# A change to a kernel

A Trainium2 kernel in Tile for eight cores. Each change is traced through the code before it is run; then its result is given, and at the end why.

## The inputs

From the reference program:

~~~python
kernel_name = 'mk_xattn_ffn_d1_seqx_r2_0ca223'
~~~

The reference program's inputs, by name, type and shape, before any split over the cores:

~~~text
x: bfloat16 [4, 1024, 1024]
ctx_1024: bfloat16 [4, 1024, 512]
L0_xattn_in_proj_w: bfloat16 [1024, 512]
L0_xattn_conv_w: bfloat16 [1024, 4]
L0_xattn_conv_b: bfloat16 [1024]
L0_xattn_x_proj_w: bfloat16 [64, 1024]
L0_xattn_dt_proj_w: bfloat16 [1024, 32]
L0_xattn_dt_proj_b: bfloat16 [1024]
L0_xattn_A_log: bfloat16 [1024, 16]
L0_xattn_D: bfloat16 [1024]
L0_ffn_W_base: bfloat16 [1024, 1024]
L0_ffn_b_base: bfloat16 [1024]
L0_ffn_W_router: bfloat16 [8, 1024]
L0_ffn_A_w: bfloat16 [8, 8, 1024]
L0_ffn_B_w: bfloat16 [8, 1024, 8]
~~~

## The kernel

This version passes the check below. Parts that the changes do not touch are left out, as marked.

~~~python
from contextlib import ExitStack
from concourse import mybir, bass
from concourse.libnrt import PhysicalAddress, get_dma_mask_from_physical, logical_to_physical_core_id
AF = mybir.ActivationFunctionType
ALU = mybir.AluOpType
ET = mybir.EngineType
bf = mybir.dt.bfloat16
f32 = mybir.dt.float32
CHUNKS = [512, 256, 256]
STARTS = [0, 512, 768]
L = 1024
P = 128
def input_shard_spec():
    b = ("core_a", "core_b")
    return {
        "x": (b, None, None),
        "ctx_1024": (b, None, None),
        "L0_xattn_in_proj_w": ("hbm", None),
        "L0_xattn_conv_w": ("hbm", None),
        "L0_xattn_conv_b": ("hbm",),
        "L0_xattn_x_proj_w": (None, "hbm"),
        "L0_xattn_dt_proj_w": ("hbm", None),
# ... lines 23 to 26 left out
def kernel(tc, ins, outs):
    with ExitStack() as ctx:
        _body(ctx, tc, ins, outs)
def _body(ctx, tc, ins, outs):
# ... lines 31 to 33 left out
    NCH = len(CHUNKS)
    TM = max(CHUNKS)
# ... lines 36 to 45 left out
    p2 = ctx.enter_context(tc.sbuf_pool(name="p2", bufs=2))
    psd = ctx.enter_context(tc.psum_pool(name="psd", bufs=2))
    psy = ctx.enter_context(tc.psum_pool(name="psy", bufs=2))
    psm = ctx.enter_context(tc.psum_pool(name="psm", bufs=2))
    def mm(out, lhsT, rhs, start, stop):
        nc.tensor.matmul(out, lhsT=lhsT, rhs=rhs, start=start, stop=stop, skip_group_check=True)
    wz = ph.tile([P, 512], bf, name="wz", tag="h")
    nc.vector.memset(wz[:], 0.0)
    wact = cst.tile([P, 2], f32, name="wact")
    nc.vector.memset(wact[:], 0.0)
    def pe_warm(n):
        wp = psm.tile([P, 512], f32, name="wp", tag="m")
        for _ in range(n):
            mm(wp[:], wz[:, 0:P], wz[:], True, True)
    def pe_dummy(n):
        wp = psm.tile([P, 512], f32, name="wd", tag="m")
        for _ in range(n):
            mm(wp[:, 0:256], wz[:, 0:P], wz[:, 0:256], True, True)
    def act_table(func):
        nc.scalar.activation(out=wact[:, 1:2], in_=wact[:, 0:1], func=func)
    ident = cst.tile([P, P], bf, name="ident")
# ... lines 67 to 69 left out
    ones = cst.tile([P, P], bf, name="ones")
    nc.vector.memset(ones[:], 1.0 / 1024.0)
    mhalf = cst.tile([P, 1], f32, name="mhalf")
    nc.vector.memset(mhalf[:], -0.5)
    al16 = cst.tile([P, 4, 16], bf, name="al16")
    nc.scalar.dma_start(out=al16[:], in_=ins["L0_xattn_A_log"][:, :].rearrange("(j p) n -> p j n", p=P))
    ipn = ph.tile([P, 4, 512], bf, name="ipn", tag="h")
    nc.sync.dma_start(out=ipn[:], in_=ins["L0_xattn_in_proj_w"][:, :].rearrange("(j p) d -> p j d", p=P))
    ctxT = pw.tile([P, 8, L], bf, name="ctxT", tag="wt")
    ctxn = [ph.tile([P, 4, 512], bf, name="ctxn0", tag="h"), ctxT[:, 4:6, :].rearrange("p a (b c) -> p (a b) c", c=512)]
    def ctx_load(g, n=1):
        nc.sync.dma_start(out=ctxn[g // 2][:, (g % 2) * 2:(g % 2) * 2 + 2 * n, :],
                          in_=ins["ctx_1024"][0, g * 256:(g + n) * 256, :].rearrange("(j p) d -> p j d", p=P))
    ctx_load(0)
    cw16 = cst.tile([P, 4, 4], bf, name="cw16")
    nc.sync.dma_start(out=cw16[:], in_=ins["L0_xattn_conv_w"][:, :].rearrange("(j p) k -> p j k", p=P))
    ctx_load(1)
    Bw = cst.tile([66, 1024], bf, name="Bw")
    dl = cst.tile([P, 4, L], bf, name="dl")
    cbd, half = dl[:, 2, 512:1024].rearrange("p (j e) -> p j e", e=P), dl[:, 3, 512:768]
    nc.vector.memset(half, 0.5)
    cb16 = cst.tile([P, 4], bf, name="cb16")
    nc.sync.dma_start(out=cb16[:], in_=ins["L0_xattn_conv_b"][:].rearrange("(j p) -> p j", p=P))
    xpn = p2.tile([64, 512], bf, name="xpn", tag="ot")
    nc.sync.dma_start(out=xpn[:], in_=ins["L0_xattn_x_proj_w"][:, :])
    dtn = cst.tile([P, 4, 32], bf, name="dtn")
    nc.sync.dma_start(out=dtn[:], in_=ins["L0_xattn_dt_proj_w"][:, :].rearrange("(j p) r -> p j r", p=P))
    db16 = cst.tile([P, 4], bf, name="db16")
    nc.sync.dma_start(out=db16[:], in_=ins["L0_xattn_dt_proj_b"][:].rearrange("(j p) -> p j", p=P))
    D16 = cst.tile([P, 4], bf, name="D16")
    nc.sync.dma_start(out=D16[:], in_=ins["L0_xattn_D"][:].rearrange("(j p) -> p j", p=P))
    sz = cst.tile([P, 4, L], bf, name="sz")
# ... lines 102 to 104 left out
    ZR = P * 2048
    ZMAP = [0, 0, 0, 0, 0, 1, 2, 3]
    zer = ctxT[:, 6:8, :].rearrange("p a b -> p (a b)")
    def z_clear():
        nc.gpsimd.memset(zer, 0.0)
    zreg = [nc.dram_tensor(f"zt{i}", [ZR + 2048], bf) for i in range(4)]
    zts = [zreg[k] for k in ZMAP]
    cds = nc.dram_tensor("cds", [16, L], bf)
    def zfill(i):
        nc.sync.dma_start(out=zreg[i][0:ZR].rearrange("(p f) -> p f", p=P), in_=zer)
    xnat = cst.tile([P, 4, 1024], bf, name="xnat")
    blk = 0
    blkof = {}
    for c in range(NCH):
        nb = CHUNKS[c] // 256
        for k in range(nb):
            blkof[(c, k)] = blk
            blk += 1
    def xnat_load(c, k):
        r0 = STARTS[c] + k * 128
        rows = bass.ds(hs * (CHUNKS[c] // 2) + r0, 128)
        b = blkof[(c, k)]
        nc.sync.dma_start(out=xnat[:, b, 0:512], in_=x[0, rows, bass.ds(hs * 512, 512)])
        nc.sync.dma_start(out=xnat[:, b, 512:1024], in_=x[0, rows, bass.ds(hn * 512, 512)])
    cbf = cst.tile([P, 4], f32, name="cbf")
    dbf = cst.tile([P, 4], f32, name="dbf")
    def casts():
        nc.vector.tensor_copy(out=cbf[:], in_=cb16[:])
        nc.vector.tensor_copy(out=dbf[:], in_=db16[:])
    Af = cst.tile([P, 4, 16], f32, name="Af")
    def a_prep():
        nc.scalar.activation(out=Af[:], in_=al16[:], func=AF.Exp)
        nc.vector.tensor_scalar(out=Af[:], in0=Af[:], scalar1=-1.0, scalar2=None, op0=ALU.mult)
    def evac(eng, out, in_):
        if eng == "A":
            nc.scalar.activation(out=out, in_=in_, func=AF.Copy)
        else:
            nc.vector.tensor_copy(out=out, in_=in_)
    nc.vector.tensor_scalar(out=cw16[:], in0=cw16[:], scalar1=0.5, scalar2=None, op0=ALU.mult)
    cdg = cst.tile([P, 16, P], bf, name="cdg")
# ... lines 145 to 148 left out
    Ddg = cst.tile([P, 4, P], bf, name="Ddg")
    nc.gpsimd.affine_select(out=Ddg[:], in_=D16[:].unsqueeze(2).to_broadcast([P, 4, P]),
                            pattern=[[0, 4], [1, P]], compare_op=ALU.is_equal, fill=0.0, base=0, channel_multiplier=-1)
    ipT = cst.tile([P, 4, 512], bf, name="ipT")
    def ip_tr():
        pts = [psm.tile([P, 512], bf, name="pti", tag="m") for _ in range(2)] + [psy.tile([P, 512], bf, name="pti", tag="y") for _ in range(2)]
        for dk in range(4):
            for j in range(4):
                nc.tensor.transpose(pts[dk][:, j * P:(j + 1) * P], ipn[:, j, dk * P:(dk + 1) * P], ident[:])
            evac("A" if dk % 2 else "D", ipT[:, dk, :], pts[dk][:])
    def ctx_tr(g, e0, e1, pool=psm, tag="m"):
        for d2 in range(2):
            pt = pool.tile([P, 2, 2, P], bf, name="pt2", tag=tag)
            for d in range(2):
                dk = d2 * 2 + d
                for j in range(2):
                    nc.tensor.transpose(pt[:, d, j, :], ctxn[g // 2][:, (g % 2) * 2 + j, dk * P:(dk + 1) * P], ident[:])
            evac(e1 if d2 else e0, ctxT[:, d2 * 2:d2 * 2 + 2, g * 256:(g + 1) * 256], pt[:].rearrange("p d j t -> p d (j t)"))
    xpT = cst.tile([P, 4, 64], bf, name="xpT")
    dtT = cst.tile([32, 512], bf, name="dtT")
    def small_tr():
        pt = psm.tile([P, 4, 64], bf, name="pt3", tag="m")
        for j in range(4):
            nc.tensor.transpose(pt[:, j, :], xpn[:, j * P:(j + 1) * P], ident[0:64, 0:64])
        evac("A", xpT[:], pt[:])
        pt = psm.tile([32, 512], bf, name="pt4", tag="m")
        for j in range(4):
            nc.tensor.transpose(pt[:, j * P:(j + 1) * P], dtn[:, j, :], ident[:])
        evac("A", dtT[:], pt[:])
    zst = cst.tile([P, 4, 2, 6], f32, name="zst")
    zmv = cst.tile([P, 4, 2], f32, name="zmv")
    zrs = cst.tile([P, 4], f32, name="zrs")
    znb = cst.tile([P, 4], f32, name="znb")
    def z_stats(js):
        for j in js:
            for k in range(2):
                nc.vector.bn_stats(out=zst[:, j, k, :], in_=sz[:, j, k * 512:(k + 1) * 512])
            nc.vector.bn_aggr(out=zmv[:, j, :], in_=zst[:, j, :, :])
    def z_fin():
        nc.vector.tensor_scalar(out=zrs[:], in0=zmv[:, :, 1], scalar1=1e-5, scalar2=None, op0=ALU.add)
        nc.gpsimd.tensor_tensor(out=zrs[:], in0=zrs[:], in1=mhalf[:, 0:1].to_broadcast([P, 4]), op=ALU.pow)
    def z_fin2():
        nc.vector.scalar_tensor_tensor(out=znb[:], in0=zmv[:, :, 0], scalar=-1.0, in1=zrs[:], op0=ALU.mult, op1=ALU.mult)
    def z_silu(js):
        for j in js:
            nc.scalar.activation(out=sz[:, j, :], in_=sz[:, j, :], func=AF.Silu, scale=zrs[:, j:j + 1], bias=znb[:, j:j + 1])
    xdr = cst.tile([64, L], bf, name="xdr")
    ya = [cst.tile([P, 4, CHUNKS[c] // 2], bf, name=f"ya{c}") for c in range(NCH)]
    gat = nc.dram_tensor("gat", [4, L, 1024], bf)
    WTH = {}
    def wt_alloc():
        WTH["w"] = WT = pw.tile([P, 8, 1098], bf, name="WT", tag="wt")
        nc.gpsimd.memset(WT[:, :, 1096:1097], -1.0 / 1024.0)
        nc.gpsimd.memset(WT[:, :, 1097:1098], 1.0 / 1024.0)
    CSb = cst.tile([P, 72], f32, name="CSb")
    nsend = 2 * sum(c // 256 for c in CHUNKS)
# ... lines 205 to 210 left out
    def dest(arm, peer):
        me = arm.logical % 8
        dphys = logical_to_physical_core_id(arm.logical - me + peer, arm.node_id_4 & 1, trn_type="TRN2")
        dpa = PhysicalAddress.from_phys(dphys)
        return dict(pid=dpa.pnc, routing_id=dpa.rid, dma_engine_mask=get_dma_mask_from_physical(arm.pa.phys, dphys))
    S = [dict() for _ in range(NCH)]
    u = cst.tile([P, 4, L], bf, name="u")
    xT = cst.tile([P, 8, 512], bf, name="xT")
    XI, XD, DU, DG = {}, {}, {}, {}
    def fe_alloc(g):
        XI[g] = xin = ph.tile([P, 4, 515], bf, name="xin", tag="h")
        if g == 0:
            nc.gpsimd.memset(xin[:, :, 0:3], 0.0)
        else:
            nc.gpsimd.tensor_copy(out=xin[:, :, 0:3], in_=halo[:])
    HL = cst.tile([P, 4, 16], bf, name="HL")
    HL0 = cst.tile([P, 16], bf, name="HL0")
    halo = cst.tile([P, 4, 3], bf, name="halo")
    def fe_in(g, o, N, ets, engs):
        c0 = g * 512
        for et in ets:
            pi = psm.tile([P, N], f32, name="pi", tag="m")
            for dk in range(4):
                mm(pi[:], ipT[:, dk, et * P:(et + 1) * P], ctxT[:, dk, c0 + o:c0 + o + N], dk == 0, dk == 3)
            evac(engs[et % 2], XI[g][:, et, 3 + o:3 + o + N], pi[:])
    IN = {}
    def fe_in0(hf, q, pool, tag, eng=None):
        o = hf * 256
        t = pool.tile([P, 2, 256], f32, name="pi0", tag=tag)
        for e in range(2):
            et = q * 2 + e
            for dk in range(4):
                mm(t[:, e, :], ipT[:, dk, et * P:(et + 1) * P], ctxT[:, dk, o:o + 256], dk == 0 and e == 0, False)
        IN[hf, q] = t
        if eng:
            fe_in0e(hf, q, eng)
    def fe_in0e(hf, q, eng):
        o = hf * 256
        evac(eng, XI[0][:, q * 2:q * 2 + 2, 3 + o:259 + o], IN[hf, q][:])
    TH = {}
    def fe_conv0(hf, q):
        o = hf * 256
        TH[hf, q] = t = psy.tile([P, 2, 256], f32, name="pv0", tag="y")
        for e in range(2):
            et = q * 2 + e
            mm(t[:, e, :], cbd[:, et, :], half, e == 0, False)
            for k in range(4):
                mm(t[:, e, :], cdg[:, et * 4 + k, :], XI[0][:, et, o + k:o + k + 256], False, False)
    def th_alloc():
        TH["t"] = pa.tile([P, 4, 2, 256], f32, name="th", tag="a")
    def fe_tanh0(hf, q):
        nc.scalar.activation(out=TH["t"][:, hf * 2 + q, :, :], in_=TH[hf, q][:], func=AF.Tanh)
    def fe_u0(hf, q):
        o = hf * 256
        nc.vector.scalar_tensor_tensor(out=u[:, q * 2:q * 2 + 2, o:o + 256], in0=TH["t"][:, hf * 2 + q, :, :], scalar=1.0,
                                       in1=TH[hf, q][:], op0=ALU.add, op1=ALU.mult)
    def fe_dt0(hf, pool, tag):
        o = hf * 256
        tiles = [pool.tile([P, 2, 256], f32, name="pd0", tag=tag) for _ in range(2)]
        for et in range(4):
            pd = tiles[et // 2][:, et % 2, :]
            mm(pd, dtT[:, et * P:(et + 1) * P], XD[0][0:32, o:o + 256], et % 2 == 0, False)
            mm(pd, dtT[:, et * P:(et + 1) * P], xdr[0:32, o:o + 256], False, False)
        for et in range(4):
            nc.scalar.activation(out=dl[:, et, o:o + 256], in_=tiles[et // 2][:, et % 2, :], func=AF.Softplus, bias=dbf[:, et:et + 1])
    def fe_halo():
        nc.gpsimd.tensor_copy(out=halo[:], in_=XI[0][:, :, 512:515])
    PV = {}
    def fe_conv_pe(g, ets):
        for et in ets:
            PV[et] = pv = psm.tile([P, 512], f32, name="pv", tag="m")
            for k in range(4):
                mm(pv[:], cdg[:, et * 4 + k, :], XI[g][:, et, k:k + 512], k == 0, k == 3)
    def fe_conv_act(g, ets):
        c0 = g * 512
        for et in ets:
            nc.scalar.activation(out=u[:, et, c0:c0 + 512], in_=PV[et][:], func=AF.Silu, scale=2.0, bias=cbf[:, et:et + 1])
    def fe_xd(g, o, N, eng, pool=psm, tag="m"):
        c0 = g * 512 + o
        px = pool.tile([64, N], f32, name="px", tag=tag)
        for et in range(4):
            mm(px[:], xpT[:, et, :], u[:, et, c0:c0 + N], et == 0, et == 3)
        if g not in XD:
            XD[g] = p2.tile([64, 512], bf, name="xd", tag="xd", bufs=1)
        evac(eng, XD[g][:, o:o + N], px[:])
    def fe_send(g, o, N, si):
        c0 = g * 512 + o
        for arm in tc.SwitchCoreId([ET.Pool], n=256):
            me = arm.logical % 8
            cc.remote_dma(xdr[:, c0:c0 + N], XD[g][:, o:o + N], remote_sem=sem_x[si], **dest(arm, me ^ 1))
    def fe_recv(g, o, N, si):
        c0 = g * 512 + o
        cc.wait_inc(sem_x[si], 16, acquire=[xdr[:, c0:c0 + N]])
    def fe_bsum(g, o=0, N=512):
        c0 = g * 512 + o
        nc.vector.tensor_tensor(out=xdr[32:64, c0:c0 + N], in0=XD[g][32:64, o:o + N], in1=xdr[32:64, c0:c0 + N], op=ALU.add)
    def fe_cst(g, o=0, N=512):
        c0 = g * 512 + o
        nc.sync.dma_start(out=cds[:, c0:c0 + N], in_=xdr[48:64, c0:c0 + N])
    def fe_c0(hf):
        o = hf * 256
        if hf == 0:
            S[0]["Cb"] = pc.tile([P, 16, 512], bf, name="Cb", tag="Cb0")
        for n in range(0, 16, 8):
            nc.sync.dma_start(out=S[0]["Cb"][:, n:n + 8, o:o + 256], in_=cds[n:n + 8, o:o + 256].unsqueeze(0).to_broadcast([P, 8, 256]))
    def fe_c(cs):
        for c in cs:
            T, cc0 = CHUNKS[c], STARTS[c]
            S[c]["Cb"] = Cb = pc.tile([P, 16, T], bf, name="Cb", tag=["Cb0", "Cb1", "Cb0"][c])
            q = 2048 // T
            for n in range(0, 16, q):
                nc.sync.dma_start(out=Cb[:, n:n + q, :], in_=cds[n:n + q, cc0:cc0 + T].unsqueeze(0).to_broadcast([P, q, T]))
    def fe_bdma(js):
        for j in js:
            dst = zts[j][0:P * 2049].rearrange("(p f) -> p f", f=2049)[:, 0:2048].rearrange("p (n t) -> n p t", t=P)[:, :, 0]
            nc.sync.dma_start(out=dst, in_=xdr[32:48, j * P:(j + 1) * P])
    def fe_bload(js):
        for j in js:
            DG[j] = dg = pc.tile([P, 2048], bf, name="dg", tag=f"dg{j % 6}")
            nc.sync.dma_start(out=dg[:], in_=zts[j][0:ZR].rearrange("(p f) -> p f", p=P))
    def fe_bt(hf):
        pb = psm.tile([P, 2, 64], f32, name="pb", tag="m")
        for j in range(2):
            o = (hf * 2 + j) * P
            mm(pb[:, j, :], XD[0][:, o:o + P], ident[0:64, 0:64], j == 0, False)
            mm(pb[:, j, :], xdr[:, o:o + P], ident[0:64, 0:64], False, True)
        XD["BT", hf] = BT = p2.tile([P, 2, 16], bf, name="BT", tag="BT")
        nc.vector.tensor_copy(out=BT[:], in_=pb[:, :, 32:48])
        for j in range(2):
            DG[hf * 2 + j] = pc.tile([P, 2048], bf, name="dg", tag=f"dg{hf * 2 + j}")
    def fe_bsel(hf, n, w):
        BT = XD["BT", hf]
        for j in range(2):
            nc.gpsimd.affine_select(out=DG[hf * 2 + j][:, n * P:(n + w) * P].rearrange("p (n t) -> p n t", t=P),
                                    in_=BT[:, j, n:n + w].unsqueeze(2).to_broadcast([P, w, P]),
                                    pattern=[[0, w], [1, P]], compare_op=ALU.is_equal, fill=0.0, base=0, channel_multiplier=-1)
    def fe_dt_pe(g, ets):
        c0 = g * 512
        for et in ets:
            PV[et] = pd = psm.tile([P, 512], f32, name="pd", tag="m")
            mm(pd[:], dtT[:, et * P:(et + 1) * P], XD[g][0:32, :], True, False)
            mm(pd[:], dtT[:, et * P:(et + 1) * P], xdr[0:32, c0:c0 + 512], False, True)
    def fe_dt_act(g, ets):
        c0 = g * 512
        for et in ets:
            nc.scalar.activation(out=dl[:, et, c0:c0 + 512], in_=PV[et][:], func=AF.Softplus, bias=dbf[:, et:et + 1])
    def fe_du(g, o, N, ets=range(4)):
        c0 = g * 512 + o
        if g not in DU:
            DU[g] = ph.tile([P, 4, 512], bf, name="du", tag="h")
        for et in ets:
            nc.vector.tensor_tensor(out=DU[g][:, et, o:o + N], in0=dl[:, et, c0:c0 + N], in1=u[:, et, c0:c0 + N], op=ALU.mult)
    def fe_xT(g, j0, eng, ets=range(4)):
        n = len(ets)
        pt = psm.tile([P, 2, n * P], bf, name="ptx", tag="m")
        for j in range(2):
            for k, et in enumerate(ets):
                nc.tensor.transpose(pt[:, j, k * P:(k + 1) * P], DU[g][:, et, (j0 + j) * P:(j0 + j + 1) * P], ident[:])
        evac(eng, xT[:, g * 4 + j0:g * 4 + j0 + 2, ets[0] * P:(ets[0] + n) * P], pt[:])
    def fe_ac(c):
        if c > 0:
            c0 = STARTS[c]
            S[c]["ac"] = ac = p2.tile([P, 4, 16], f32, name="ac", tag="ac")
            nc.vector.tensor_tensor(out=ac[:], in0=Af[:], in1=dl[:, :, c0:c0 + 1].to_broadcast([P, 4, 16]), op=ALU.mult)
            nc.scalar.activation(out=ac[:], in_=ac[:], func=AF.Exp)
    def sc_alloc(c):
        S[c]["yg"] = pw.tile([P, 2, 4, CHUNKS[c] // 2], bf, name="yg", tag=f"yg{c}")
    PIECES = []
# ... lines 379 to 384 left out
    NP = len(PIECES)
    AT, HT, HP, PY = {}, {}, {}, {}
    def p_clear(i):
        if i >= NP:
            return
        c, et, n0, nn, t0, T = PIECES[i]
        AT[i] = pa.tile([P, nn, T], f32, name="a", tag="a")
        nc.gpsimd.memset(AT[i][:, :, 0:1], 0.0)
    def p_exp(i, a=0, b=16):
        if i >= NP:
            return
        c, et, n0, nn, t0, T = PIECES[i]
        for n in range(a, min(b, nn)):
            nc.scalar.activation(out=AT[i][:, n, 1:T], in_=dl[:, et, t0 + 1:t0 + T], func=AF.Exp, scale=Af[:, et, n0 + n:n0 + n + 1])
    def hp_tile(t, et):
        if (t, et) not in HP:
            HP[(t, et)] = p2.tile([P, 16], bf, name="hp", tag="hp", bufs=6)
        return HP[(t, et)]
    def p_carry(i):
        c, et, n0, nn, t0, T = PIECES[i]
        t1 = t0 + T
        if t1 == L:
            return
        last = HT[i][:, :, T - 1:T]
        if t1 == 256:
            nc.vector.tensor_copy(out=HL0[:, n0:n0 + nn].unsqueeze(2), in_=last)
        elif i >= HL_FROM:
            hp = hp_tile(t1, et)
            nc.vector.tensor_tensor(out=hp[:, n0:n0 + nn].unsqueeze(2), in0=S[c + 1]["ac"][:, et, n0:n0 + nn].unsqueeze(2),
                                    in1=last, op=ALU.mult)
        else:
            nc.vector.tensor_copy(out=HL[:, et, n0:n0 + nn].unsqueeze(2), in_=last)
    def p_late0():
        ac = p2.tile([P, 16], f32, name="ac0", tag="ac0", bufs=1)
        nc.vector.tensor_tensor(out=ac[:], in0=Af[:, 0, :], in1=dl[:, 0, 256:257].to_broadcast([P, 16]), op=ALU.mult)
        nc.scalar.activation(out=ac[:], in_=ac[:], func=AF.Exp)
        return ac
    def p_late0b(ac):
        nc.vector.tensor_tensor(out=hp_tile(256, 0)[:], in0=ac[:], in1=HL0[:], op=ALU.mult)
    def p_late_carry():
        for et in range((HL_FROM + 3) // 4):
            n1 = min(16, (HL_FROM - et * 4) * 4)
            nc.vector.tensor_tensor(out=hp_tile(512, et)[:, 0:n1], in0=S[1]["ac"][:, et, 0:n1], in1=HL[:, et, 0:n1], op=ALU.mult)
    DB = {}
    def p_scan(i, hf):
        p_db(i, hf)
        p_ts(i, hf)
    def p_db(i, hf):
        c, et, n0, nn, t0, T = PIECES[i]
        nb, hn_, per = T // P, nn // 2, 512 // T
        if hf == 0:
            HT[i] = ph.tile([P, nn, T], bf, name="h", tag="h")
        DB[i, hf] = db = psd.tile([P, hn_, T], f32, name="db", tag="db")
        for b in range(2):
            nA = n0 + hf * hn_ + b * per
            for j in range(nb):
                mm(db[:, b * per:(b + 1) * per, j * P:(j + 1) * P], xT[:, t0 // P + j, et * P:(et + 1) * P],
                   DG[t0 // P + j][:, nA * P:(nA + per) * P], j == 0, False)
            if t0 > 0:
                mm(db[:, b * per:(b + 1) * per, 0:1], ident[:], HP[(t0, et)][:, nA:nA + per].unsqueeze(2), False, True)
    def p_ts(i, hf):
        c, et, n0, nn, t0, T = PIECES[i]
        hn_, db = nn // 2, DB[i, hf]
        nc.vector.tensor_tensor_scan(
            out=HT[i][:, hf * hn_:(hf + 1) * hn_, :].rearrange("p n t -> p (n t)"),
            data0=AT[i][:, hf * hn_:(hf + 1) * hn_, :].rearrange("p n t -> p (n t)"),
            data1=db[:].rearrange("p n t -> p (n t)"), initial=0.0, op0=ALU.mult, op1=ALU.add)
    def p_mul(i, hf=None):
        c, et, n0, nn, t0, T = PIECES[i]
        a, b = (0, nn) if hf is None else (hf * nn // 2, (hf + 1) * nn // 2)
        h = HT[i]
        eng = nc.gpsimd if hf is None else nc.vector
        eng.tensor_tensor(out=h[:, a:b, :], in0=h[:, a:b, :], in1=S[c]["Cb"][:, n0 + a:n0 + b, t0 - STARTS[c]:t0 - STARTS[c] + T], op=ALU.mult)
    def p_sum(i):
        if not 0 <= i < NP:
            return
        c, et, n0, nn, t0, T = PIECES[i]
        if n0 == 0:
            PY[(t0, et)] = py = psy.tile([P, T], f32, name="py", tag="y")
            mm(py[:], Ddg[:, et, :], u[:, et, t0:t0 + T], True, False)
        py = PY[(t0, et)]
        for n in range(nn):
            mm(py[:], ident[:], HT[i][:, n, :], False, n0 + n == 15)
    def gate_aps(i):
        c, et, n0, nn, t0, T = PIECES[i]
        h = CHUNKS[c] // 2
        a0, a1 = (t0 - STARTS[c]) // h, (t0 - STARTS[c] + T) // h
        return (S[c]["yg"][:, a0:a1, et, :], PY[(t0, et)][:].rearrange("p (a t) -> p a t", t=h),
                sz[:, et, t0:t0 + T].rearrange("p (a t) -> p a t", t=h))
    def p_gate(i):
        if not 0 <= i < NP:
            return
        c, et, n0, nn, t0, T = PIECES[i]
        if n0 + nn < 16:
            return
        yg, py, z = gate_aps(i)
        if c == 0 and et < 3:
            evac("A", yg, py)
        else:
            nc.vector.tensor_tensor(out=yg, in0=py, in1=z, op=ALU.mult)
    def p_gate_z(i):
        yg, py, z = gate_aps(i)
        nc.gpsimd.tensor_tensor(out=yg, in0=yg, in1=z, op=ALU.mult)
    def ysl(c, i, t0, t1):
        if i < 4:
            return S[c]["yg"][:, bass.ds(hp_, 1), i, t0:t1].rearrange("p a t -> p (a t)")
        return ya[c][:, i - 4, t0:t1]
    def y_send(c):
        yg = S[c]["yg"]
        for arm in tc.SwitchCoreId([ET.Pool], n=256):
            me = arm.logical % 8
            cc.remote_dma(ya[c][:], yg[:, 1 - me % 2, :, :], remote_sem=sem_y[c], **dest(arm, me ^ 1))
    WS = {}
    def w_load(jp):
        WS[jp] = wn = pw.tile([P, 2, 1024], bf, name="wn", tag="wn")
        r = bass.ds((hs if jp < 2 else hn) * 512 + (jp % 2) * 256, 256)
        for q, hv in ((0, hs), (1, hn)):
            nc.sync.dma_start(out=wn[:, :, q * 512:(q + 1) * 512],
                              in_=ins["L0_ffn_W_base"][r, bass.ds(hv * 512, 512)].rearrange("(j p) d -> p j d", p=P))
    def w_tr(jp, k2):
        WT = WTH["w"]
        wn = WS[jp]
        pt = psm.tile([P, 4, 256], bf, name="ptw", tag="m")
        for k in range(4):
            for j in range(2):
                nc.tensor.transpose(pt[:, k, j * P:(j + 1) * P], wn[:, j, (k2 * 4 + k) * P:(k2 * 4 + k + 1) * P], ident[:])
        evac("A", WT[:, k2 * 4:k2 * 4 + 4, jp * 256:(jp + 1) * 256], pt[:])
    def wr_load():
        stg = pw.tile([P, 2048], bf, name="stg", tag="wn")
        WS["ran"] = ran = stg[0:72, 0:1024]
        for q, hv in ((0, hs), (1, hn)):
            nc.sync.dma_start(out=ran[0:8, q * 512:(q + 1) * 512], in_=ins["L0_ffn_W_router"][:, bass.ds(hv * 512, 512)])
            nc.sync.dma_start(out=ran[8:72, q * 512:(q + 1) * 512],
                              in_=ins["L0_ffn_A_w"][:, :, bass.ds(hv * 512, 512)].rearrange("e r d -> (e r) d"))
        WS["bwn"] = bwn = stg[:, 1024:1536].rearrange("p (o e r) -> p o e r", o=8, e=8)
        for e in range(8):
            for q, hv in ((0, hs), (1, hn)):
                nc.sync.dma_start(out=bwn[:, q * 4:(q + 1) * 4, e, :],
                                  in_=ins["L0_ffn_B_w"][e, bass.ds(hv * 512, 512), :].rearrange("(j p) r -> p j r", p=P))
        for q, hv in ((0, hs), (1, hn)):
            nc.sync.dma_start(out=Bw[64:65, q * 512:(q + 1) * 512], in_=ins["L0_ffn_b_base"][bass.ds(hv * 512, 512)].unsqueeze(0))
    def wr_tr():
        WT = WTH["w"]
        ran, bwn = WS["ran"], WS["bwn"]
        pt = psm.tile([P, 8, 72], bf, name="ptr", tag="m")
        for k in range(8):
            nc.tensor.transpose(pt[:, k, :], ran[:, k * P:(k + 1) * P], ident[0:72, 0:72])
        evac("A", WT[:, :, 1024:1096], pt[:])
        pt = psm.tile([64, 8, P], bf, name="ptb", tag="m")
        for ob in range(8):
            nc.tensor.transpose(pt[:, ob, :], bwn[:, ob, :, :].rearrange("p e r -> p (e r)"), ident[:])
        nc.scalar.activation(out=Bw[0:64, :], in_=pt[:].rearrange("p a b -> p (a b)"), func=AF.Copy, scale=2.0)
    def w_cs(g):
        WT = WTH["w"]
        if g == 2:
            pcs = psm.tile([P, 72], f32, name="pcs2", tag="m")
            for k in range(8):
                mm(pcs[:], ones[:], WT[:, k, 1024:1096], k == 0, k == 7)
            nc.scalar.activation(out=CSb[:], in_=pcs[:], func=AF.Copy, scale=1024.0)
            return
        if g == 0:
            WS["cs"] = p2.tile([1, 1024], bf, name="cs", tag="ot")
        cs = WS["cs"]
        pcs = psm.tile([P, 512], f32, name="pcs", tag="m")
        for k in range(8):
            mm(pcs[:], ones[:], WT[:, k, g * 512:(g + 1) * 512], k == 0, k == 7)
        nc.scalar.activation(out=cs[:, g * 512:(g + 1) * 512], in_=pcs[0:1, :], func=AF.Copy, scale=1024.0)
        if g == 1:
            nc.sync.dma_start(out=Bw[65:66, :], in_=cs[:])
    F = {}
    def ffn_x2(c, k):
        b = blkof[(c, k)]
        f = F[(c, k)] = {}
        if k == 0:
            cc.wait_inc(sem_y[c], 16, acquire=[ya[c][:]])
        f["x2"] = x2 = p2.tile([P, 8, P], bf, name="x2", tag="x2", bufs=1)
        f["sq"] = sq = p2.tile([P, 8, P], bf, name="sq", tag="sq", bufs=1)
        for g in range(2):
            pp = psm.tile([P, 4, P], f32, name="pp", tag="m")
            for i in range(4):
                mm(pp[:, i, :], xnat[:, b, (g * 4 + i) * P:(g * 4 + i + 1) * P], ident[:], i == 0, False)
            for i in range(4):
                mm(pp[:, i, :], ident[:], ysl(c, g * 4 + i, k * P, (k + 1) * P), False, i == 3)
            evac("A", x2[:, g * 4:(g + 1) * 4, :], pp[:])
        nc.gpsimd.tensor_tensor(out=sq[:], in0=x2[:], in1=x2[:], op=ALU.mult)
    def ffn_pr(c, k):
        WT = WTH["w"]
        f = F[(c, k)]
        x2, sq = f["x2"], f["sq"]
        f["pr"] = pr = psm.tile([P, 75], f32, name="pr", tag="m")
        for i in range(8):
            mm(pr[:, 0:74], x2[:, i, :], WT[:, i, 1024:1098], i == 0, False)
        for i in range(8):
            mm(pr[:, 74:75], sq[:, i, :], ones[:, 0:1], False, i == 7)
    def ffn_a(c, k):
        f = F[(c, k)]
        f["ra"] = ra = p2.tile([P, 75], f32, name="ra", tag="ra", bufs=1)
        f["nm"] = nm = ra[:, 72:73]
        f["va"] = va = p2.tile([P, 2], f32, name="va", tag="va")
        f["rs"] = va[:, 1:2]
        f["lc"] = lc = p2.tile([P, 72], f32, name="lc", tag="lc", bufs=1)
        f["m8"] = m8 = p2.tile([P, 8], f32, name="m8", tag="m8")
        f["gw"] = gw = p2.tile([P, 8], f32, name="gw", tag="gw")
        return [
# ... lines 589 to 593 left out
            lambda: nc.vector.tensor_scalar(out=gw[:], in0=lc[:, 0:8], scalar1=m8[:, 0:1], scalar2=None, op0=ALU.subtract)]
    def ffn_rs(c, k):
        f = F[(c, k)]
        nc.gpsimd.tensor_tensor(out=f["rs"], in0=f["va"][:, 0:1], in1=mhalf[:], op=ALU.pow)
    def ffn_exp(c, k):
        f = F[(c, k)]
        nc.scalar.activation(out=f["gw"][:], in_=f["gw"][:], func=AF.Exp, scale=f["rs"])
    def ffn_g(c, k, g):
        WT = WTH["w"]
        f = F[(c, k)]
        if g == 0:
            f["t1"] = p2.tile([P, 1024], bf, name="t1", tag="t1", bufs=1)
        po = psm.tile([P, 512], f32, name="po", tag="m")
        for i in range(8):
            mm(po[:], f["x2"][:, i, :], WT[:, i, g * 512:(g + 1) * 512], i == 0, i == 7)
        nc.scalar.activation(out=f["t1"][:, g * 512:(g + 1) * 512], in_=po[:], func=AF.Copy, scale=f["rs"])
    def ffn_b(c, k):
        f = F[(c, k)]
        gw, m8, lc, rs, nm = f["gw"], f["m8"], f["lc"], f["rs"], f["nm"]
        gs = p2.tile([P, 1], f32, name="gs", tag="gs")
        f["hg"] = hg = p2.tile([P, 66], bf, name="hg", tag="hg", bufs=1)
# ... lines 615 to 622 left out
    def ffn_aug(c, k):
        f = F[(c, k)]
        pg = psm.tile([66, P], bf, name="pg", tag="m")
        nc.tensor.transpose(pg[:], f["hg"][:], ident[:])
        f["aug"] = aug = p2.tile([66, P], bf, name="aug", tag="aug")
        evac("A", aug[:], pg[:])
    def ffn_out(c, k, eng, halves=(0, 1)):
        f = F[(c, k)]
        b = blkof[(c, k)]
        if 0 in halves:
            f["ot"] = p2.tile([P, 1024], bf, name="ot", tag="ot")
        ot = f["ot"]
        for g in halves:
            po = psm.tile([P, 512], f32, name="po2", tag="m")
            mm(po[:], ident[:], xnat[:, b, g * 512:(g + 1) * 512], True, False)
            for i in range(4):
                mm(po[:, i * P:(i + 1) * P], ysl(c, g * 4 + i, k * P, (k + 1) * P), ident[:], False, False)
            if eng == "A":
                mm(po[:], ident[:], f["t1"][:, g * 512:(g + 1) * 512], False, False)
            mm(po[:], f["aug"][:], Bw[:, g * 512:(g + 1) * 512], False, True)
            if eng == "A":
                evac("A", ot[:, g * 512:(g + 1) * 512], po[:])
            else:
                nc.vector.tensor_tensor(out=ot[:, g * 512:(g + 1) * 512], in0=po[:], in1=f["t1"][:, g * 512:(g + 1) * 512], op=ALU.add)
    def ffn_tail(c, k):
        WT = WTH["w"]
# ... lines 649 to 651 left out
        f["x2"] = x2 = p2.tile([P, 8, P], bf, name="x2", tag="x2", bufs=1)
        f["sq"] = sq = p2.tile([P, 8, P], bf, name="sq", tag="sq", bufs=1)
        por = [psd.tile([P, 512], f32, name="por", tag="db") for _ in range(2)]
        pog = [psm.tile([P, 512], f32, name="pog0", tag="m"), psy.tile([P, 512], f32, name="pog1", tag="y")]
        pp = [psm.tile([P, 4, P], f32, name="pp", tag="m") for _ in range(2)]
        def pp_y(g):
            for i in range(4):
                mm(pp[g][:, i, :], ident[:], ysl(c, g * 4 + i, k * P, (k + 1) * P), False, i == 3)
        def por_y(g):
            for i in range(4):
                mm(por[g][:, i * P:(i + 1) * P], ysl(c, g * 4 + i, k * P, (k + 1) * P), ident[:], False, False)
        for g in range(2):
            for i in range(4):
                mm(pp[g][:, i, :], xnat[:, b, (g * 4 + i) * P:(g * 4 + i + 1) * P], ident[:], i == 0, False)
            if g == 0:
                pp_y(0)
        for g in range(2):
            mm(por[g][:], ident[:], xnat[:, b, g * 512:(g + 1) * 512], True, False)
        por_y(0)
        evac("A", x2[:, 0:4, :], pp[0][:])
        nc.vector.tensor_tensor(out=sq[:, 0:4, :], in0=x2[:, 0:4, :], in1=x2[:, 0:4, :], op=ALU.mult)
        for i in range(4):
            mm(pog[0][:], x2[:, i, :], WT[:, i, 0:512], i == 0, False)
        pp_y(1)
        evac("A", x2[:, 4:8, :], pp[1][:])
        nc.vector.tensor_tensor(out=sq[:, 4:8, :], in0=x2[:, 4:8, :], in1=x2[:, 4:8, :], op=ALU.mult)
        por_y(1)
        ffn_pr(c, k)
        for j, op in enumerate(ffn_a(c, k)):
            op()
            if j == 3:
                ffn_rs(c, k)
        for i in range(4, 8):
            mm(pog[0][:], x2[:, i, :], WT[:, i, 0:512], False, i == 7)
        for i in range(8):
            mm(pog[1][:], x2[:, i, :], WT[:, i, 512:1024], i == 0, i == 7)
        ffn_exp(c, k)
        for op in ffn_b(c, k):
            op()
        t1 = p2.tile([P, 1024], bf, name="t1", tag="t1", bufs=1)
        f["ot"] = ot = p2.tile([P, 1024], bf, name="ot", tag="ot")
        ffn_aug(c, k)
        for g in range(2):
            mm(por[g][:], f["aug"][:], Bw[:, g * 512:(g + 1) * 512], False, True)
        for g in range(2):
            nc.scalar.activation(out=t1[:, g * 512:(g + 1) * 512], in_=pog[g][:], func=AF.Copy, scale=f["rs"])
            nc.vector.tensor_tensor(out=ot[:, g * 512:(g + 1) * 512], in0=por[g][:], in1=t1[:, g * 512:(g + 1) * 512], op=ALU.add)
            o_send(c, k, [g], 3 + g)
    def o_send(c, k, halves=(0, 1), si=None):
        Tt = CHUNKS[c] // 2
        for arm in tc.SwitchCoreId([ET.Pool], n=256):
            me = arm.logical % 8
            bb, hh = me // 2, me % 2
            r0 = STARTS[c] + hh * Tt + k * P
            for q in halves:
                col = (q ^ hh) * 512
                cc.remote_dma(gat[bb, r0:r0 + P, col:col + 512], F[(c, k)]["ot"][:, q * 512:(q + 1) * 512],
                              remote_sem=sem_o[blkof[(c, k)] if si is None else si], **dest(arm, 0))
    def store(c, k):
        Tt, c0 = CHUNKS[c] // 2, STARTS[c]
        with tc.If(pid2 == 0):
            ge = gat[:, c0:c0 + 2 * Tt, :].rearrange("b (h t) d -> b h t d", h=2)[:, :, k * P:(k + 1) * P, :]
            oe = out[:, c0:c0 + 2 * Tt, :].rearrange("b (h t) d -> b h t d", h=2)[:, :, k * P:(k + 1) * P, :]
            cc.wait_inc(sem_o[blkof[(c, k)]], 2 * (4 * 16 + 4 * 8), acquire=[gat[:, c0 + h * Tt + k * P:c0 + h * Tt + (k + 1) * P, :] for h in range(2)])
            for h in range(2):
                nc.sync.dma_start(out=oe[:, h], in_=ge[:, h])
    def store_half(c, g, si):
        Tt, c0 = CHUNKS[c] // 2, STARTS[c]
        with tc.If(pid2 == 0):
            r = [(slice(c0 + h * Tt, c0 + (h + 1) * Tt), slice((g ^ h) * 512, (g ^ h) * 512 + 512)) for h in range(2)]
            cc.wait_inc(sem_o[si], 4 * 16 + 4 * 8, acquire=[gat[:, a, b] for a, b in r])
            for a, b in r:
                nc.sync.dma_start(out=out[:, a, b], in_=gat[:, a, b])
    LAG = 3
    hooks, mid = {}, {}
    def at(i, *fs):
        hooks.setdefault(i, []).extend(fs)
    def after(i, hf, *fs):
        mid.setdefault((i, hf), []).extend(fs)
    def ffn_steps(s0, c, k):
        A, B = {}, {}
        def run(D, mk, *js):
            def go():
                if not D:
                    D["l"] = mk(c, k)
                for j in js:
                    D["l"][j]()
            return go
        at(s0, lambda: ffn_x2(c, k))
        at(s0 + 1, lambda: ffn_pr(c, k))
        after(s0 + 2, 0, run(A, ffn_a, 0, 1, 3), lambda: ffn_rs(c, k))
        after(s0 + 2, 1, run(A, ffn_a, 2))
        after(s0 + 3, 0, run(A, ffn_a, 4))
        after(s0 + 3, 1, run(A, ffn_a, 5))
        at(s0 + 3, lambda: ffn_g(c, k, 0), lambda: ffn_exp(c, k))
        after(s0 + 4, 0, run(B, ffn_b, 0, 1))
        after(s0 + 4, 1, run(B, ffn_b, 2, 3))
        at(s0 + 4, lambda: ffn_g(c, k, 1))
        after(s0 + 5, 0, run(B, ffn_b, 4))
        after(s0 + 5, 1, run(B, ffn_b, 5))
        at(s0 + 5, lambda: ffn_aug(c, k))
        at(s0 + 6, lambda: ffn_out(c, k, "A"))
        at(s0 + 7, lambda: o_send(c, k))
    HL_FROM = 15
    EXP_SKIP = {7, 12}
    at(2, lambda: p_mul(1))
    at(3, lambda: ctx_tr(2, "A", "A"), lambda: ctx_tr(3, "A", "A"))
    after(3, 0, lambda: z_stats([2]))
    after(3, 1, lambda: z_stats([3]), lambda: z_fin())
    after(4, 0, lambda: z_fin2())
    at(4, lambda: fe_alloc(1), lambda: fe_in(1, 0, 512, [0, 1], "AA"), *[lambda j=j: zfill(j) for j in range(4)])
    at(5, lambda: fe_in(1, 0, 512, [2, 3], "AA"), lambda: xnat_load(0, 0))
    at(6, lambda: fe_conv_pe(1, [0, 1]), lambda: wt_alloc(), lambda: wr_load())
    at(7, lambda: fe_conv_act(1, [0, 1]), lambda: z_silu([0, 1, 2, 3]))
    at(8, lambda: fe_conv_pe(1, [2, 3]), lambda: fe_conv_act(1, [2, 3]), lambda: xnat_load(0, 1))
    at(9, lambda: fe_xd(1, 0, 512, "A"), lambda: fe_send(1, 0, 512, 2), lambda: p_gate_z(1), lambda: p_gate_z(3), lambda: wr_tr(), lambda: w_load(0))
    at(10, lambda: w_tr(0, 0), lambda: w_tr(0, 1), lambda: w_load(1), lambda: fe_recv(1, 0, 512, 2), lambda: fe_bsum(1), lambda: fe_bdma([4, 5, 6, 7]), lambda: fe_cst(1))
    at(11, lambda: w_cs(2), lambda: fe_dt_pe(1, [0, 1]), lambda: fe_bload([4, 5]), lambda: fe_c([1]), lambda: p_gate_z(7))
    at(12, lambda: fe_dt_act(1, [0, 1]))
    at(13, lambda: fe_dt_pe(1, [2, 3]), lambda: fe_dt_act(1, [2, 3]), lambda: w_tr(1, 0), lambda: w_tr(1, 1), lambda: w_load(2))
    at(14, lambda: fe_ac(1), lambda: fe_ac(2), lambda: fe_du(1, 0, 512))
    at(15, lambda: p_late_carry(), lambda: fe_xT(1, 0, "A"), lambda: fe_xT(1, 2, "A"), lambda: sc_alloc(1), lambda: p_gate_z(11))
    at(16, lambda: w_tr(2, 0), lambda: w_tr(2, 1), lambda: w_load(3))
    at(17, lambda: w_tr(3, 0), lambda: w_tr(3, 1))
    at(18, lambda: y_send(0), lambda: fe_bload([6, 7]), lambda: fe_c([2]))
    at(19, lambda: xnat_load(1, 0), lambda: xnat_load(2, 0))
    at(20, lambda: w_cs(0))
    at(21, lambda: w_cs(1))
    at(23, lambda: sc_alloc(2))
    at(26, lambda: y_send(1))
    ffn_steps(19, 0, 0)
    ffn_steps(23, 0, 1)
    ffn_steps(27, 1, 0)
    at(28, lambda: store(0, 0))
    at(31, lambda: store(0, 1))
    with tc.manual_schedule(engines={ET.Activation, ET.Pool, ET.DVE, ET.PE, ET.SP}):
        act_table(AF.Exp)
        z_clear()
        pe_warm(8)
        a_prep()
        ip_tr()
        casts()
        ctx_tr(0, "D", "A")
        ctx_tr(1, "D", "A", psy, "y")
        fe_alloc(0)
        pe_dummy(4)
        fe_in0(0, 0, psd, "db", "D")
        fe_in0(0, 1, psd, "db", "A")
        z_stats([0])
        th_alloc()
        fe_conv0(0, 0)
        fe_conv0(0, 1)
        fe_tanh0(0, 0)
        fe_u0(0, 0)
        fe_tanh0(0, 1)
        small_tr()
        fe_in0(1, 0, psm, "m")
        fe_u0(0, 1)
        act_table(AF.Softplus)
        fe_xd(0, 0, 256, "D", psy, "y")
        fe_send(0, 0, 256, 0)
        fe_in0e(1, 0, "D")
        fe_in0(1, 1, psm, "m", "D")
        z_stats([1])
        for i in range(3):
            p_clear(i)
        fe_recv(0, 0, 256, 0)
        fe_dt0(0, psy, "y")
        fe_bt(0)
        fe_bsel(0, 0, 4)
        fe_bsel(0, 4, 4)
        fe_bsel(0, 8, 8)
        fe_bsum(0, 0, 256)
        fe_cst(0, 0, 256)
        fe_c0(0)
        fe_du(0, 0, 256)
        fe_conv0(1, 0)
        fe_xT(0, 0, "D")
        sc_alloc(0)
        p_exp(0, 0, 4)
        fe_tanh0(1, 0)
# ... lines 833 to 840 left out
        fe_u0(1, 1)
        fe_xd(0, 256, 256, "A")
        fe_send(0, 256, 256, 1)
        fe_halo()
        p_exp(1, 4)
        act_table(AF.Softplus)
        p_ts(0, 1)
        p_carry(0)
        p_scan(1, 0)
        fe_recv(0, 256, 256, 1)
        fe_dt0(1, psy, "y")
        fe_bt(1)
        p_clear(3)
        p_clear(4)
        fe_bsel(1, 0, 4)
        fe_bsel(1, 4, 4)
        fe_bsel(1, 8, 8)
        p_mul(0)
        fe_bsum(0, 256, 256)
        fe_cst(0, 256, 256)
        fe_c0(1)
        p_db(1, 1)
        fe_du(0, 256, 256, [0])
        fe_xT(0, 2, "A", [0])
        p_ts(1, 1)
        p_carry(1)
        fe_du(0, 256, 256, [1, 2, 3])
        p_late0b(p_late0())
        p_exp(2)
        fe_xT(0, 2, "A", [1, 2, 3])
        p_exp(3)
        p_exp(4)
        for i in range(2, NP + LAG):
            if i < NP:
                p_clear(i + 3)
                p_scan(i, 0)
                for f in mid.get((i, 0), []):
                    f()
            if 2 < i < NP:
                p_carry(i - 1)
                p_mul(i - 1)
            if i == NP - 1:
                p_mul(i, 0)
            p_sum(i - LAG)
            if i < NP:
# ... lines 886 to 888 left out
            if i == NP - 1:
                p_mul(i, 1)
            p_gate(i - LAG)
            for hk in hooks.get(i, []):
                hk()
            if i not in EXP_SKIP:
                if i - 1 in EXP_SKIP:
                    p_exp(i + 2)
# ... lines 897 to 903 left out
~~~

## The check

Each version is built for the chip and then run in the instruction-level simulator with its race detector on. The run must end, and the outputs must be finite and agree with the reference within bounds. A version can fail by a data race, a semaphore race, a deadlock, NaN or inf, wrong values, a read of memory that it has not written, or a refusal by the build. The simulator fills memory that was never written with NaN and refuses most reads of bytes that still belong to an earlier tile. Tile gives a tile its slot at its first write; tiles of one tag take their slots in the order in which the code first writes them, while other ready work may be reordered; a deadlock over slots is found when the kernel is built.

## Change 1, to the kernel above

~~~diff
--- before.py
+++ after.py
@@ -167,14 +167,15 @@
     xpT = cst.tile([P, 4, 64], bf, name="xpT")
     dtT = cst.tile([32, 512], bf, name="dtT")
     def small_tr():
-        pt = psm.tile([P, 4, 64], bf, name="pt3", tag="m")
+        both = psd.tile([P, 2, 1024], bf, name="pts", tag="db")
+        pt = both[:, 0, 0:256].rearrange("p (j k) -> p j k", k=64)
         for j in range(4):
             nc.tensor.transpose(pt[:, j, :], xpn[:, j * P:(j + 1) * P], ident[0:64, 0:64])
-        evac("A", xpT[:], pt[:])
-        pt = psm.tile([32, 512], bf, name="pt4", tag="m")
+        evac("A", xpT[:], pt)
+        pt = both[0:32, 1, 0:512]
         for j in range(4):
             nc.tensor.transpose(pt[:, j * P:(j + 1) * P], dtn[:, j, :], ident[:])
-        evac("A", dtT[:], pt[:])
+        evac("A", dtT[:], pt)
     zst = cst.tile([P, 4, 2, 6], f32, name="zst")
     zmv = cst.tile([P, 4, 2], f32, name="zmv")
     zrs = cst.tile([P, 4], f32, name="zrs")
@@ -236,7 +237,9 @@
     IN = {}
     def fe_in0(hf, q, pool, tag, eng=None):
         o = hf * 256
-        t = pool.tile([P, 2, 256], f32, name="pi0", tag=tag)
+        if hf == 0 and q == 0:
+            IN["t"] = pool.tile([P, 2, 2, 256], f32, name="pi0", tag=tag)
+        t = IN["t"][:, q, :, :] if hf == 0 else pool.tile([P, 2, 256], f32, name="pi0", tag=tag)[:]
         for e in range(2):
             et = q * 2 + e
             for dk in range(4):
@@ -246,7 +249,7 @@
             fe_in0e(hf, q, eng)
     def fe_in0e(hf, q, eng):
         o = hf * 256
-        evac(eng, XI[0][:, q * 2:q * 2 + 2, 3 + o:259 + o], IN[hf, q][:])
+        evac(eng, XI[0][:, q * 2:q * 2 + 2, 3 + o:259 + o], IN[hf, q])
     TH = {}
     def fe_conv0(hf, q):
         o = hf * 256
@@ -524,12 +527,13 @@
         for q, hv in ((0, hs), (1, hn)):
             nc.sync.dma_start(out=Bw[64:65, q * 512:(q + 1) * 512], in_=ins["L0_ffn_b_base"][bass.ds(hv * 512, 512)].unsqueeze(0))
     def wr_tr():
-        WT = WTH["w"]
-        ran, bwn = WS["ran"], WS["bwn"]
+        WT, ran = WTH["w"], WS["ran"]
         pt = psm.tile([P, 8, 72], bf, name="ptr", tag="m")
         for k in range(8):
             nc.tensor.transpose(pt[:, k, :], ran[:, k * P:(k + 1) * P], ident[0:72, 0:72])
         evac("A", WT[:, :, 1024:1096], pt[:])
+    def wb_tr():
+        bwn = WS["bwn"]
         pt = psm.tile([64, 8, P], bf, name="ptb", tag="m")
         for ob in range(8):
             nc.tensor.transpose(pt[:, ob, :], bwn[:, ob, :, :].rearrange("p e r -> p (e r)"), ident[:])
@@ -728,7 +732,7 @@
         hooks.setdefault(i, []).extend(fs)
     def after(i, hf, *fs):
         mid.setdefault((i, hf), []).extend(fs)
-    def ffn_steps(s0, c, k):
+    def ffn_steps(s0, c, k, fast=False):
         A, B = {}, {}
         def run(D, mk, *js):
             def go():
@@ -739,22 +743,33 @@
             return go
         at(s0, lambda: ffn_x2(c, k))
         at(s0 + 1, lambda: ffn_pr(c, k))
-        after(s0 + 2, 0, run(A, ffn_a, 0, 1, 3), lambda: ffn_rs(c, k))
-        after(s0 + 2, 1, run(A, ffn_a, 2))
-        after(s0 + 3, 0, run(A, ffn_a, 4))
-        after(s0 + 3, 1, run(A, ffn_a, 5))
-        at(s0 + 3, lambda: ffn_g(c, k, 0), lambda: ffn_exp(c, k))
-        after(s0 + 4, 0, run(B, ffn_b, 0, 1))
-        after(s0 + 4, 1, run(B, ffn_b, 2, 3))
-        at(s0 + 4, lambda: ffn_g(c, k, 1))
-        after(s0 + 5, 0, run(B, ffn_b, 4))
-        after(s0 + 5, 1, run(B, ffn_b, 5))
-        at(s0 + 5, lambda: ffn_aug(c, k))
-        at(s0 + 6, lambda: ffn_out(c, k, "A"))
-        at(s0 + 7, lambda: o_send(c, k))
+        if not fast:
+            after(s0 + 2, 0, run(A, ffn_a, 0, 1, 3))
+            after(s0 + 2, 1, run(A, ffn_a, 2), lambda: ffn_rs(c, k))
+            after(s0 + 3, 0, run(A, ffn_a, 4))
+            after(s0 + 3, 1, run(A, ffn_a, 5))
+            at(s0 + 3, lambda: ffn_g(c, k, 0), lambda: ffn_exp(c, k))
+            after(s0 + 4, 0, run(B, ffn_b, 0, 1))
+            after(s0 + 4, 1, run(B, ffn_b, 2, 3))
+            at(s0 + 4, lambda: ffn_g(c, k, 1))
+            after(s0 + 5, 0, run(B, ffn_b, 4, 5))
+            at(s0 + 5, lambda: ffn_aug(c, k))
+            at(s0 + 6, lambda: ffn_out(c, k, "A"))
+            at(s0 + 7, lambda: o_send(c, k))
+        else:
+            after(s0 + 2, 0, run(A, ffn_a, 0, 1, 3))
+            after(s0 + 2, 1, run(A, ffn_a, 2, 4, 5), lambda: ffn_rs(c, k))
+            at(s0 + 2, lambda: ffn_g(c, k, 0), lambda: ffn_exp(c, k))
+            after(s0 + 3, 0, run(B, ffn_b, 0, 1, 2, 3))
+            after(s0 + 3, 1, run(B, ffn_b, 4, 5))
+            at(s0 + 3, lambda: ffn_g(c, k, 1))
+            after(s0 + 4, 0, lambda: ffn_aug(c, k))
+            at(s0 + 4, lambda: ffn_out(c, k, "A"))
+            at(s0 + 5, lambda: o_send(c, k))
     HL_FROM = 15
     EXP_SKIP = {7, 12}
-    at(2, lambda: p_mul(1))
+    after(2, 0, lambda: fe_du(0, 256, 256, [1, 2, 3]))
+    at(2, lambda: p_mul(1), lambda: fe_xT(0, 2, "A", [1, 2, 3]))
     at(3, lambda: ctx_tr(2, "A", "A"), lambda: ctx_tr(3, "A", "A"))
     after(3, 0, lambda: z_stats([2]))
     after(3, 1, lambda: z_stats([3]), lambda: z_fin())
@@ -764,24 +779,27 @@
     at(6, lambda: fe_conv_pe(1, [0, 1]), lambda: wt_alloc(), lambda: wr_load())
     at(7, lambda: fe_conv_act(1, [0, 1]), lambda: z_silu([0, 1, 2, 3]))
     at(8, lambda: fe_conv_pe(1, [2, 3]), lambda: fe_conv_act(1, [2, 3]), lambda: xnat_load(0, 1))
-    at(9, lambda: fe_xd(1, 0, 512, "A"), lambda: fe_send(1, 0, 512, 2), lambda: p_gate_z(1), lambda: p_gate_z(3), lambda: wr_tr(), lambda: w_load(0))
-    at(10, lambda: w_tr(0, 0), lambda: w_tr(0, 1), lambda: w_load(1), lambda: fe_recv(1, 0, 512, 2), lambda: fe_bsum(1), lambda: fe_bdma([4, 5, 6, 7]), lambda: fe_cst(1))
-    at(11, lambda: w_cs(2), lambda: fe_dt_pe(1, [0, 1]), lambda: fe_bload([4, 5]), lambda: fe_c([1]), lambda: p_gate_z(7))
+    at(9, lambda: fe_xd(1, 0, 512, "A"), lambda: fe_send(1, 0, 512, 2), lambda: p_gate_z(1), lambda: p_gate_z(3), lambda: wr_tr())
+    at(10, lambda: wb_tr(), lambda: w_load(0), lambda: fe_recv(1, 0, 512, 2), lambda: fe_bsum(1), lambda: fe_bdma([4, 5, 6, 7]), lambda: fe_cst(1))
+    at(11, lambda: fe_dt_pe(1, [0, 1]), lambda: fe_bload([4, 5]), lambda: fe_c([1]), lambda: p_gate_z(7))
     at(12, lambda: fe_dt_act(1, [0, 1]))
-    at(13, lambda: fe_dt_pe(1, [2, 3]), lambda: fe_dt_act(1, [2, 3]), lambda: w_tr(1, 0), lambda: w_tr(1, 1), lambda: w_load(2))
-    at(14, lambda: fe_ac(1), lambda: fe_ac(2), lambda: fe_du(1, 0, 512))
-    at(15, lambda: p_late_carry(), lambda: fe_xT(1, 0, "A"), lambda: fe_xT(1, 2, "A"), lambda: sc_alloc(1), lambda: p_gate_z(11))
-    at(16, lambda: w_tr(2, 0), lambda: w_tr(2, 1), lambda: w_load(3))
-    at(17, lambda: w_tr(3, 0), lambda: w_tr(3, 1))
+    at(13, lambda: fe_dt_pe(1, [2, 3]), lambda: fe_dt_act(1, [2, 3]))
+    after(14, 0, lambda: fe_du(1, 0, 512))
+    at(14, lambda: fe_xT(1, 0, "A"), lambda: fe_xT(1, 2, "A"), lambda: fe_ac(1), lambda: fe_ac(2))
+    after(15, 1, lambda: p_late_carry())
+    at(15, lambda: w_tr(0, 0), lambda: w_tr(0, 1), lambda: w_load(1), lambda: sc_alloc(1), lambda: p_gate_z(11))
+    at(16, lambda: w_tr(1, 0), lambda: w_tr(1, 1), lambda: w_load(2))
+    at(17, lambda: w_tr(2, 0), lambda: w_tr(2, 1), lambda: w_load(3))
     at(18, lambda: y_send(0), lambda: fe_bload([6, 7]), lambda: fe_c([2]))
-    at(19, lambda: xnat_load(1, 0), lambda: xnat_load(2, 0))
+    at(18, lambda: w_cs(2))
+    at(19, lambda: w_tr(3, 0), lambda: w_tr(3, 1), lambda: xnat_load(1, 0), lambda: xnat_load(2, 0))
     at(20, lambda: w_cs(0))
     at(21, lambda: w_cs(1))
     at(23, lambda: sc_alloc(2))
     at(26, lambda: y_send(1))
     ffn_steps(19, 0, 0)
     ffn_steps(23, 0, 1)
-    ffn_steps(27, 1, 0)
+    ffn_steps(27, 1, 0, True)
     at(28, lambda: store(0, 0))
     at(31, lambda: store(0, 1))
     with tc.manual_schedule(engines={ET.Activation, ET.Pool, ET.DVE, ET.PE, ET.SP}):
@@ -794,7 +812,7 @@
         ctx_tr(0, "D", "A")
         ctx_tr(1, "D", "A", psy, "y")
         fe_alloc(0)
-        pe_dummy(4)
+        small_tr()
         fe_in0(0, 0, psd, "db", "D")
         fe_in0(0, 1, psd, "db", "A")
         z_stats([0])
@@ -804,7 +822,6 @@
         fe_tanh0(0, 0)
         fe_u0(0, 0)
         fe_tanh0(0, 1)
-        small_tr()
         fe_in0(1, 0, psm, "m")
         fe_u0(0, 1)
         act_table(AF.Softplus)
@@ -861,13 +878,13 @@
         fe_c0(1)
         p_db(1, 1)
         fe_du(0, 256, 256, [0])
+        act_table(AF.Exp)
         fe_xT(0, 2, "A", [0])
+        ac0 = p_late0()
         p_ts(1, 1)
         p_carry(1)
-        fe_du(0, 256, 256, [1, 2, 3])
-        p_late0b(p_late0())
+        p_late0b(ac0)
         p_exp(2)
-        fe_xT(0, 2, "A", [1, 2, 3])
         p_exp(3)
         p_exp(4)
         for i in range(2, NP + LAG):
~~~

### Trace

1. The diff, hunk by hunk.
 - `small_tr`: two `psm` tiles become one `psd` tile `both` [P,2,1024] bf16, tag "db".
 - `fe_in0`/`fe_in0e`: for `hf == 0`, one `psd` tile [P,2,2,256] f32 kept in `IN["t"]`; `IN[hf,q]` now holds an access pattern.
 - `wr_tr` is split and its second half becomes `wb_tr`.
 - `ffn_steps` gains `fast`; `ffn_rs` and the `ffn_a`/`ffn_b` steps are regrouped.
 - Hooks: `fe_du`/`fe_xT` of g 0, ets 1 to 3 go to trip 2. `w_load`, `w_tr`, `w_cs(2)`, `fe_du(1)`, `fe_xT(1)` and `p_late_carry` move. Block (1,0) runs fast.
 - Prologue: `pe_dummy(4)` goes, `small_tr` moves ahead, `act_table(AF.Exp)` is added and `p_late0` moves ahead of `p_ts(1,1)`.

2. PSUM space. `both` is 2·1024·2 = 4096 bytes and the new `pi0` is 2·2·256·4 = 4096 bytes. In `p_db`, `per = 512 // T` and two `b` turns give hn_·T = 1024 fp32 = 4096 bytes, so a "db" slot was already two banks. psd 4 + psy 2 + psm 2 = 8 banks. The total is unchanged.

3. Do the two parts of `both` collide between PE and ScalarE? `both[:, 0, 0:256]` lies in bank 0 of the slot and `both[0:32, 1, 0:512]` starts at byte 2048, which is bank 1. ScalarE reads bank 0 while PE writes bank 1. The Trainium skill's PSUM page makes the collision one of bank and quadrant, so separate banks are clean. The evacuations read exactly what was written: 4·64 columns on 128 partitions, and 4·128 columns on 32. Transpose runs of 64 and 128 elements are even and word-aligned.

4. Accumulation in `IN["t"]`. q 0 fills 512 fp32 of one bank, q 1 the next. The start flag `dk == 0 and e == 0` clears that q's bank only; e = 1 then overwrites clear bits, and dk 1 to 3 add. By the PSUM page one such start clears a single 2 KiB bank, so q 1's start cannot damage q 0. The hf 1 branch takes `[:]` at creation, matching the dropped `[:]` in `fe_in0e`.

5. Slots of "db": `both`, `pi0`, then the first two `db` tiles. `both` frees after two ScalarE copies, `pi0` after one DVE and one ScalarE evacuation, all earlier in program order than `p_db`. No reader of an earlier tile stands behind its successor. `small_tr` needs `xpn`, `dtn` and `ident`, all produced before it by code that needs nothing from it.

6. Does holding DU[0] longer block tag "h"? First writes run wz, ipn, ctxn0, xin, du, HT0, HT1, HT2, HT3. The bufs line is left out. With four slots HT3 takes DU[0]'s slot, and its last reader is `fe_xT` in the hooks of trip 2, before trip 3; with five, HT4 does. Three slots would put HT2 on it, ahead of `fe_du` on DVE. Yet LAG = 3 keeps HT i-3 in use until `p_sum` in trip i, so a ring meant for overlap has at least four. Not shown, and not counted as a fault.

7. Who needs xT for ets 1 to 3? Pieces 0 to 3 are et 0 (`p_gate_z(1)`, `p_gate_z(3)` end its halves, `HL_FROM` gives four pieces per et). Piece 4 is the first with et 1, in trip 4. The writes in trip 2 precede it.

8. `p_late0` needs only `Af` and dl column 256 of et 0, written by `fe_dt0(1)`. `p_late0b(ac0)` still follows `p_carry(1)`, which completes HL0, and precedes `p_db(2,0)`, which reads HP[(256,0)].

9. Trip 14: DU[1] is written at mid (14,0), before `p_sum(11)`. With five slots it takes HT10's slot, freed in trip 13. With four, DVE waits for `p_sum(11)`; PE reaches that after `p_db(14,0)` and needs only Pool's product of HT11, made earlier. The wait ends. dl for group 1 is finished in trip 13. `fe_xT(1)` fills blocks 4 to 7 before piece 16.

10. `p_late_carry` at mid (15,1): is HL[:,3,0:12] complete? Piece 14's `p_carry` stands in trip 15 after mid (15,0). The second-half call is among left-out lines, but their place is after `p_sum`. S[1]["ac"] comes from trip 14's hooks. `p_db(16,0)` reads HP[(512,0)] one trip later. `p_carry(15)` writes columns 12 to 15 of et 3, which piece 22 is first to read.

11. Tag "wn": stg, then wn 0 to 3. `w_load(0)` now follows `wb_tr`, the last reader of stg. Then w_tr(0)/load(1) in 15, w_tr(1)/load(2) in 16, w_tr(2)/load(3) in 17, w_tr(3) in 19. Each load follows its predecessor's last read, so even one slot cannot cycle, and the SP queue waits only on earlier PE work.

12. Weight readers. `w_cs(2)` in 18 reads columns 1024:1096, written in 9, and CSb is first needable by `ffn_a` in 21. `w_cs(0)` in 20 needs jp 0 and 1; `w_cs(1)` in 21 needs jp 2 and 3, done in 19. `ffn_g` starts in 22. Bw row 65 leaves in 21 and `ffn_out` reads it in 25.

13. psm over `fe_dt_pe(1,[0,1])`: its two tiles hold both slots from hook 11 to `fe_dt_act` in 12. The old `w_cs(2)` stood before them and is gone; nothing new on psm sits between. `wb_tr` is evacuated in hook 10.

14. Fast block (1,0), s0 = 27. Could its new t1 (bufs=1) overtake block (0,1)? `ffn_out(0,1)` is registered at 29 by the earlier call, so its matmul on t1 precedes `ffn_g(1,0,0)` in the same hook list. ra and lc of (0,1) last serve `ffn_b` by (28,0); the new ones start at (29,0). hg: aug of (0,1) in 28, new hg in 30. x2 of (0,1) is last read in hook 27, ahead of `ffn_x2(1,0)`.

15. NP: 16 pieces in chunk 0, 8 and 8 after, so 32. All fast mids are at most (31,0) and do run; the send in hook 32 is within NP + LAG.

16. `ffn_rs` after ops 4 and 5: op 5 is `gw = lc - m8`, which uses no rs. Op 4 is left out; nothing printed shows it reading rs, and `ffn_exp` applies rs as its scale afterwards. `ffn_exp` and `ffn_g` come in the hooks after `ffn_rs`. In the slow form op 2 before rs matches the tail, where rs comes after op 3.

17. Weighing: no semaphore count changes, and the moves keep producers ahead of consumers. The riskiest new access is the overlapped reuse of t1 in trip 29, closed by the registration order of `ffn_steps(23, ...)` before `ffn_steps(27, ...)`. The remaining doubts are the hidden "h" count and op 4. The forecast is a pass.

Verdict before the run: it passes the check (chance of passing: 86 in 100).

### Result

The version passed the check.

## Why change 1 passed

A near version read memory that it had not written, or went out of bounds:

~~~text
concourse.bass_interp.WorkerFailure: Worker process crashed during simulation: 1 (exit code 1), 2 (exit code 1), 3 (exit code 1), 4 (exit code 1), 5 (exit code 1), 6 (exit code 1), 7 (exit code 1), 8 (exit code 1)
Worker 1 raised RuntimeError: Attempt to read data for sbuf tensor HL_196 (id: 44) accessed memory that's partially uninitialized
(The other workers' errors are in this exception's `raised`, and on stderr.)
~~~

From that version to this one:

~~~diff
--- before.py
+++ after.py
@@ -787,5 +787,5 @@
     after(14, 0, lambda: fe_du(1, 0, 512))
     at(14, lambda: fe_xT(1, 0, "A"), lambda: fe_xT(1, 2, "A"), lambda: fe_ac(1), lambda: fe_ac(2))
-    after(15, 0, lambda: p_late_carry())
+    after(15, 1, lambda: p_late_carry())
     at(15, lambda: w_tr(0, 0), lambda: w_tr(0, 1), lambda: w_load(1), lambda: sc_alloc(1), lambda: p_gate_z(11))
     at(16, lambda: w_tr(1, 0), lambda: w_tr(1, 1), lambda: w_load(2))
~~~

The place most easily broken is `p_late_carry`, moved from the hooks of trip 15 into its mid list. It reads `HL[:, et, 0:n1]` with `n1 = min(16, (HL_FROM - et * 4) * 4)`; `HL_FROM = 15` gives n1 = 12 for et 3. Columns 8 to 11 of HL's et 3 come from `p_carry(14)`, which trip 15 writes as `p_carry(i - 1)`, after the `mid.get((i, 0), [])` loop.

The near version registered it with `after(15, 0, ...)`. There the read is written before that `p_carry`, so HL is only partly written. Its message says just this: tensor `HL_196` was "partially uninitialized". The deciding rule, that a read must follow the write of its bytes, comes from the check and the message. `HL` is one `cst` tile that, in the printed code, only `p_carry` writes, each piece its own columns, so nothing else fills those columns.

`after(15, 1, ...)` puts the read after `p_carry(14)`; the loop running second-half mids is among left-out lines, but the run's pass agrees with that place. `S[1]["ac"]` is ready from trip 14's `fe_ac(1)`, and `p_db(16, 0)` reads `HP[(512, 0)]` one trip later.

The trace in hindsight. The forecast was right. Step 10 decided it: it placed piece 14's `p_carry` after mid (15,0) and the read in the second half, the very line on which the near version differs. Step 17 nevertheless named t1 in trip 29 as riskiest, not HL.

Step 6 is right in "first writes run wz, ipn, ctxn0, xin, du, HT0": `p_ts(0, 0)` and `p_scan(1, 0)` are written before trip 2, and `fe_du(0, 0, 256)` precedes both, so that order holds; its slot count stayed a guess, the bufs line being left out. Step 10 is false in one harmless detail: by `p_db` a piece with T = 256 covers eight columns, so chunk 1 has two pieces per et; piece 22 reads columns 0 to 7 of et 3, and columns 12 to 15 are first read by piece 23. 

Steps 6 and 9 rested on that count, step 10 on the second-half call and step 16 on op 4 of `ffn_a`. The pass settles these doubts for the simulator; a chip run is not run.

To carry over. When a reader of a buffer filled piece by piece moves to an earlier hook in a software-pipelined loop, list the last piece it reads and check that this piece's write stands before the new place within the same trip.
